# A change to a kernel

A Trainium2 kernel in raw Bass. Each change is traced through the code before it is run; then its result is given, and at the end why.

## The inputs

The reference program's inputs, by name, type and shape:

~~~text
x: float32 [2, 1024, 256]
ctx_1024: float32 [2, 77, 256]
L0_xattn_W_attn: float32 [256, 768]
L0_xattn_b_attn: float32 [768]
L0_xattn_W_proj: float32 [256, 256]
L0_xattn_b_proj: float32 [256]
L0_ffn_W_fc: float32 [1024, 256]
L0_ffn_ln_w: float32 [1024]
L0_ffn_ln_b: float32 [1024]
L0_ffn_W_proj: float32 [256, 1024]
~~~

## The kernel

This version passes the check below. Parts that the changes do not touch are left out, as marked.

~~~python
from contextlib import ExitStack
import concourse.bass as bass
from concourse import mybir
F32 = mybir.dt.float32
BF16 = mybir.dt.bfloat16
F16 = mybir.dt.float16
ALU = mybir.AluOpType
ACT = mybir.ActivationFunctionType
AX = mybir.AxisListType
B, T, D = 2, 1024, 256
MEM = 77
NH, HD = 16, 16
H = 1024
P = 128
KD = D // P
HG = 4
GB = NH // HG
NG = B * GB
S = MEM + T
KB = -(-S // P)
LAST = S - (KB - 1) * P
SP = 1104
CH = 512
NC = B * T // CH
CB = T // CH
TT = CH // P
HJ = H // P
LN_EPS = 1e-5
TERN_EPS = 1e-6
BIG = -1e30
LOWEST = -3.0e38
PAIRS = [(0, 0), (0, 1), (0, 2), (1, 0), (1, 1), (2, 0)]
KR = len(PAIRS) * HD
KM = KR + 3
BLOCKS = [[0, 3, 1, 2, 4], [0, 7, 1, 6, 2, 5, 3, 4, 8]]
STEPS = []
for _c in range(CB):
# ... lines 38 to 41 left out
NS = len(STEPS)
CEND = [max(s for s, st in enumerate(STEPS) if st[0] == c) for c in range(CB)]
DIAG = []
for _c, _j, _col, _tok, _w in STEPS:
    _a, _b = max(_tok, _j * P - MEM), min(_tok + _w, _j * P - MEM + P)
    DIAG.append((_a - _tok, _b - _a) if _b > _a else None)
NDIAG = sum(d is not None for d in DIAG)
UNITS = []
for _c in range(CB):
    _u = []
    for _i in range(_c * TT, (_c + 1) * TT):
        _n = MEM + P * (_i + 1)
        _u += [(_i, _s, _s * CH, min(CH, _n - _s * CH)) for _s in range(-(-_n // CH))]
    _u.sort(key=lambda u: u[3])
    _steps = sorted((n for n, st in enumerate(STEPS) if st[0] == _c), key=lambda n: (-STEPS[n][4], n))
    _steps.remove(CEND[_c])
    _mine = dict(zip(_steps, _u[1:])) | {CEND[_c]: _u[0]}
    UNITS += [_mine[n] for n in sorted(_mine)]
NU = len(UNITS)
assert NU == NS
UA = sum(u[0] < TT for u in UNITS)
MSLOTS = max(u[1] for u in UNITS) + 1
LOADS = len(PAIRS)
PRIME, DMA_PRIME = 1, 16
PB = 4
LAG = 2
def build(nc, x, ctx_in, w_attn, b_attn, w_proj, b_proj, w_fc, ln_w, ln_b, w_out, out):
    q_scr = nc.dram_tensor("q_scr", [NG, HG, HD, 3, T], BF16).ap()
    k_scr = nc.dram_tensor("k_scr", [NG, HG, HD, 3, SP], BF16).ap()
    v_scr = nc.dram_tensor("v_scr", [NG, KB * P, 2 * HG * HD], F32).ap()
    y_scr = nc.dram_tensor("y_scr", [B, GB, P, T], F32).ap()
    m_scr = nc.dram_tensor("m_scr", [3, HG * TT, P], BF16).ap()
# ... lines 74 to 78 left out
    with ExitStack() as es:
        def sb(name, shape, dt=F32):
            return es.enter_context(nc.sbuf_tensor(name, shape, dt))
        def sem(name):
            return es.enter_context(nc.semaphore(name))
        def sems(name, n):
            return [sem(f"{name}{i}") for i in range(n)]
        ps = es.enter_context(nc.psum_tensor("ps", [P, 8, CH], F32))
        ident = sb("ident", [P, P])
        identh = sb("identh", [P, P], BF16)
# ... lines 89 to 104 left out
        stq_m = [sb(f"stq_m{i}", [P, HG, T], BF16) for i in range(2)]
        stk_m = [sb(f"stk_m{i}", [P, HG, SP], BF16) for i in range(2)]
        stq_e = [sb(f"stq_e{i}", [P, HG, T], BF16) for i in range(2)]
        stk_e = [sb(f"stk_e{i}", [P, HG, SP], BF16) for i in range(2)]
        vst = [sb(f"vst{i}", [P, KB, HG, 2 * HD]) for i in range(2)]
        probs = [sb(f"probs{i}", [P, HG, CH]) for i in range(PB)]
        window = sb("window", [P, S], BF16)
        junk = [sb(f"junk{i}", [P, CH], BF16) for i in range(2)]
        mpart = [sb(f"mpart{i}", [P, HG, TT, MSLOTS]) for i in range(CB)]
        negm = sb("negm", [P, HG * TT])
        mres = sb("mres", [P, HG * TT])
        mparts = sb("mparts", [P, 3, HG * TT], BF16)
        mrows = sb("mrows", [3 * HG * TT, P], BF16)
# ... lines 118 to 145 left out
        def room(t, first, shape, dt=F32):
            v = t[:, :, :].rearrange("p a b -> p (a b)").bitcast(F32)
            a, b = shape
            words = a * b // (1 if dt == F32 else 2)
            v = v[:, first:first + words]
            return (v if dt == F32 else v.bitcast(dt)).rearrange("p (a b) -> p a b", b=b)
# ... lines 152 to 173 left out
        dve_w, dve_a, dve_b, pool_own = sem("dve_w"), sem("dve_a"), sem("dve_b"), sem("pool_own")
# ... lines 175 to 184 left out
        r_ready, v_full, v_ready = sem("r_ready"), sem("v_full"), sem("v_ready")
        qk_st, v_st = sems("qk_st", 2 * KD), sems("v_st", TT)
        m_ld = sems("m_ld", 2)
        e_ld = sems("e_ld", 2)
        vs_ld = sems("vs_ld", 2)
        mx_full, mx_read = sems("mx_full", 2), sems("mx_read", 2)
        mp_ready, mt_full, mr_ready = sem("mp_ready"), sem("mt_full"), sem("mr_ready")
        mr_st, mr_ld = sem("mr_st"), sem("mr_ld")
        sc_full, pr_ready, sel_ready = sems("sc_full", 2), sems("pr_ready", 2), sems("sel_ready", 2)
        pv_done = sem("pv_done")
# ... lines 195 to 198 left out
        pj_full, x2_ready, dve_x, x2c_ready = sem("pj_full"), sem("x2_ready"), sem("dve_x"), sem("x2c_ready")
# ... lines 200 to 204 left out
        XT = ps[:, 0:2, :]
        QK = [ps[:, 2, :], ps[:, 3, :], ps[:, 6, :], ps[:, 7, :]]
        VV = [ps[:, 4, 0:D], ps[:, 5, 0:D]]
        CT = ps[:, 6, 0:B * KD * MEM]
        WT = [ps[:, 6, :].bitcast(F16), ps[:, 7, :].bitcast(F16)]
        CC = [ps[:, 0, 0:D], ps[:, 1, 0:D]]
        SC = [ps[:, 0:2, :], ps[:, 2:4, :]]
        MX = [ps[:, 4, :], ps[:, 5, :]]
        ACC = ps[:, 6, :]
        MT = ps[0:3 * HG * TT, 7, 0:P // 2].bitcast(BF16)
        YT = [ps[:, 0:2, :], ps[:, 2:4, :]]
        AT, LN = ps[:, 0:2, :], ps[:, 2:4, :]
        FC = [ps[:, 4, :], ps[:, 5, :]]
        FO = ps[:, 6:8, :]
        block = es.enter_context(nc.Block())
        def not_first(n):
            return not isinstance(n, int) or n > 0
        def prime(eng, value, *signals):
            for signal in signals:
                eng.sem_inc(signal, value)
        def wait_apart(eng, signal, count):
            if not isinstance(count, int):
                count = eng.to_reg(count)
            eng.wait_ge(const_ready, 6)
            eng.wait_ge(signal, count)
        def wait_all(eng, *waits):
            waits = [(sig, count if isinstance(count, int) else eng.to_reg(count)) for sig, count in waits]
            for signal, count in waits:
                eng.wait_ge(signal, count)
        def occ(i, off):
            return i + off // 2
        @block.sync
        def _(sp):
            prime(sp, PRIME, *sc_full)
            def load_x(n):
                if not_first(n):
                    sp.wait_ge(xn_ready, TT * n)
                sp.dma_start(x_a[:, :, :], x_ch[n]).then_inc(x_ld, 16)
# ... lines 243 to 246 left out
            sp.dma_start(bqk[:, :], b_attn[0:2 * D].rearrange("(m p) -> p m", p=P),
                         allow_slow_non_contiguous=True).then_inc(qkvw_ld, 16)
            sp.dma_start(bv[:, :], b_attn[2 * D:3 * D].partition_broadcast(P)).then_inc(qkvw_ld, 16)
            sp.dma_start(raw_fc, w_fc.rearrange("(p j) d -> p j d", j=HJ)).then_inc(fc_ld, 16)
# ... lines 251 to 265 left out
            v_tiles = v_st_view[:, MEM:S].rearrange("b (c i p) g d -> b c i p g d", i=TT, p=P)
            def store_chunk(n, more):
                for m in range(2 * KD):
                    sp.wait_ge(p3_ready, 2 * KD * n + m + 1)
                    dst = (q_tiles if m < KD else k_tiles)[n // CB, n % CB, m % KD]
                    sp.dma_start(dst, parts[m][:, :, :]).then_inc(qk_st[m], 16)
                    if m == 1 and more:
                        load_x(n + 2)
                for tt in range(TT):
                    sp.wait_ge(v_ready, TT * n + tt + 1)
                    sp.dma_start(v_tiles[n // CB, n % CB, tt],
                                 vtile[:, tt, :, :].rearrange("p (g h) d -> p g (h d)", g=GB)).then_inc(v_st[tt], 16)
            def stored(chunks):
                for done in qk_st + v_st:
                    sp.wait_ge(done, 16 * chunks)
            def load_stack(q_dst, k_dst, g, done):
                for r, (qa, ka) in enumerate(PAIRS):
                    rows = slice(r * HD, (r + 1) * HD)
                    sp.dma_start(q_dst[rows, :, :], q_scr[g, :, :, qa, :].rearrange("h d t -> d h t")).then_inc(done, 16)
                    sp.dma_start(k_dst[rows, :, 0:S], k_scr[g, :, :, ka, 0:S].rearrange("h d t -> d h t"))\
                        .then_inc(done, 16)
            def load_values(v_dst, g, done):
                sp.dma_start(v_dst[:, 0:KB - 1, :, :].rearrange("p j h d -> p j (h d)"),
                             v_scr[g, 0:(KB - 1) * P, :].rearrange("(j p) d -> p j d", p=P)).then_inc(done, 16)
                sp.dma_start(v_dst[0:LAST, KB - 1, :, :].rearrange("p h d -> p (h d)"),
                             v_scr[g, (KB - 1) * P:S, :]).then_inc(done, 16)
            def copy_stack(par, loads, *before):
                wait_all(sp, *before, (m_ld[par], 16 * 2 * LOADS * loads))
                sp.dma_start(stq_e[par][0:KR, :, :], stq_m[par][0:KR, :, :]).then_inc(e_ld[par], 16)
                sp.dma_start(stk_e[par][0:KR, :, 0:S], stk_m[par][0:KR, :, 0:S]).then_inc(e_ld[par], 16)
            def place_max_rows(par, c, q):
                sp.wait_ge(mr_ready, q + 1)
                sp.dma_start(m_scr.rearrange("a r t -> (a r) t"), mrows[:, :]).then_inc(mr_st, 16)
                sp.wait_ge(mr_st, 16 * q + 16)
                sp.dma_start(stq_e[par][KR:KM, :, c * CH:(c + 1) * CH],
                             m_scr.rearrange("a (h i) t -> a h (i t)", h=HG)).then_inc(mr_ld, 16)
            with sp.Fori(0, NC - 2) as n:
                store_chunk(n, True)
# ... lines 304 to 311 left out
            load_values(vst[0], 0, vs_ld[0])
            copy_stack(0, 1)
            stored(NC)
            place_max_rows(0, 0, 0)
            def slot(i, u, more_m, more_e):
                g = 2 * i + u
                place_max_rows(u, 1, 2 * g + 1)
                if more_e:
                    copy_stack(1 - u, occ(i, u + 1) + 1, (sc_full[1], PRIME + NS * g))
                if more_m:
                    wait_all(sp, (mx_full[1], 2 * NU * (g + 1)), (e_ld[u], 16 * 2 * (i + 1)))
                    load_stack(stq_m[u], stk_m[u], g + 2, m_ld[u])
                if more_e:
                    sp.wait_ge(pv_done, PB + NS * g)
                    load_values(vst[1 - u], g + 1, vs_ld[1 - u])
                sp.wait_ge(y_ready[0], PRIME + g + 1)
                sp.dma_start(y_scr[g // GB, g % GB, :, 0:CH], ystage[0][:, :]).then_inc(y_st[0], 16)
                if more_e:
                    place_max_rows(1 - u, 0, 2 * g + 2)
                sp.wait_ge(y_ready[1], PRIME + g + 1)
                sp.dma_start(y_scr[g // GB, g % GB, :, CH:T], ystage[1][:, :]).then_inc(y_st[1], 16)
            with sp.Fori(0, NG // 2 - 1) as i:
                slot(i, 0, True, True)
# ... lines 335 to 337 left out
            for c in range(CB):
                sp.wait_ge(y_st[c], DMA_PRIME + 16 * NG)
            y_ch = y_scr.rearrange("b g p (c t) -> b c p g t", c=CB)
            def load(n):
                if not_first(n):
                    sp.wait_ge(yt_full, 2 * n)
                sp.dma_start(yraw[:, :, :], y_ch[n // CB, n % CB]).then_inc(c_ld, 16)
                if not_first(n):
                    sp.wait_ge(xb_ready, n)
                sp.dma_start(x_a[:, :, :], x_ch[n]).then_inc(x3_ld, 16)
            def store(n):
                sp.wait_ge(o_ready, TT * n + TT)
                sp.dma_start(out_ch[n], o_t[:, :, :]).then_inc(o_st, 16)
# ... lines 351 to 359 left out
        def _(pool):
# ... lines 361 to 381 left out
            def token_deviations(n):
                pool.wait_ge(ve_ready, n + 1)
                pool.tensor_tensor(rs[:, :], ve[:, :], nhalf[:, :], ALU.pow).then_inc(rs_ready, 1)
            def third_parts(n):
                for m in range(2 * KD):
                    pool.wait_ge(p2_ready, 2 * KD * n + m + 1)
                    pool.tensor_tensor(parts[m][:, 2, :], resid[m][:, :], parts[m][:, 1, :],
                                       ALU.subtract).then_inc(p3_ready, 1)
# ... lines 390 to 400 left out
            def slot(i, u):
                g = 2 * i + u
                for s, (c, j, col, tok, w) in enumerate(STEPS):
                    if DIAG[s] is None:
                        continue
                    a, dw = DIAG[s]
                    rows = P if j < KB - 1 else LAST
                    for k in range(2):
                        wait_apart(pool, pr_ready[k], PRIME + NS * g + s + 1)
                        part = probs[(NS * u + s) % PB][0:rows, 2 * k:2 * k + 2, a:a + dw]
                        pool.affine_select(out=part, in_=part, compare_op=ALU.is_ge, fill=0.0,
                                           base=tok + a + MEM - P * j, pattern=[[0, 2], [1, dw]],
                                           channel_multiplier=-1).then_inc(sel_ready[k], 1)
# ... lines 414 to 418 left out
            def with_bias(n):
                pool.wait_ge(x3_ld, 16 * n + 16)
                if not_first(n):
                    pool.wait_ge(x2_ready, 2 * n)
                pool.tensor_tensor(xb[:, :, :], x_a[:, :, :],
                                   bpr[:, :].rearrange("p (o d) -> p o d", o=1).to_broadcast([P, TT, D]),
                                   ALU.add).then_inc(xb_ready, 1)
            def deviations(n):
                pool.wait_ge(ve3, n + 1)
                pool.tensor_tensor(rs[:, :], ve[:, :], nhalf[:, :], ALU.pow).then_inc(rs3, 1)
            def hidden_deviations(n, pair):
                pool.wait_ge(ve4, 2 * n + pair + 1)
                pool.tensor_tensor(rs_h[pair][:, :], ve_h[pair][:, :], nhalf[:, 0:2], ALU.pow).then_inc(rs4, 1)
            def squares(n):
                for j in range(HG):
                    pool.wait_ge(gel_ready, HJ * n + j + 1)
                    pool.tensor_tensor(sq[0][:, j, :], gel[j], gel[j], ALU.mult).then_inc(sq_ready[0], 1)
            def with_c2(n):
                if not_first(n):
                    pool.wait_ge(o_ready, TT * n)
                pool.tensor_tensor(x2c[:, :, :], x2[:, :, :],
                                   c2[:, :].rearrange("p (o d) -> p o d", o=1).to_broadcast([P, TT, D]),
                                   ALU.add).then_inc(x2c_ready, 1)
# ... lines 442 to 455 left out
        def _(act):
# ... lines 457 to 460 left out
            def turned_chunk(n):
                act.wait_ge(xT_full, n + 1)
                if not_first(n):
                    act.wait_ge(v_full, TT * n)
                for k in range(KD):
                    act.activation(xnT[:, k, :], XT[:, k, :], ACT.Copy).then_inc(xT_evac, 1)
            def first_parts(n):
                for m in range(2 * KD):
                    act.wait_ge(qk_full, 2 * KD * n + m + 1)
                    if not_first(n):
                        act.wait_ge(qk_st[m], 16 * n)
                    act.activation(parts[m][:, 0, :], QK[m], ACT.Identity, bias=bqk[:, m:m + 1]).then_inc(p1_ready, 1)
# ... lines 473 to 489 left out
            def slot(i, u):
                g = 2 * i + u
                def save(c):
                    act.wait_ge(pv_done, PB + NS * g + CEND[c] + 1)
                    act.wait_ge(y_st[c], DMA_PRIME + 16 * g)
                    act.activation(ystage[c][:, :], ACC, ACT.Copy).then_inc(y_ready[c], 1)
                for s, (c, j, col, tok, w) in enumerate(STEPS):
                    rows = P if j < KB - 1 else LAST
                    for k in range(2):
                        act.wait_ge(sc_full[k], PRIME + NS * g + s + 1)
                        act.wait_ge(pv_done, NS * g + s + 1)
                        act.activation(probs[(NS * u + s) % PB][0:rows, 2 * k:2 * k + 2, 0:w], SC[k][0:rows, :, 0:w],
                                       ACT.Exp, scale=HD ** -0.5).then_inc(pr_ready[k], 1)
                    if s == CEND[0] + LAG:
                        save(0)
                save(1)
# ... lines 506 to 508 left out
            with act.Fori(0, NC) as n:
# ... lines 510 to 518 left out
                for j in range(HG, HJ):
                    act.wait_ge(gel_ready, HJ * n + j + 1)
                    act.activation(sq[1][:, j % HG, :], gel[j], ACT.Square).then_inc(sq_ready[1], 1)
        @block.vector
        def _(dve):
            prime(dve, DMA_PRIME, o_st)
            own = [0]
            def chain(ins, signal=dve_w):
                own[0] += 1
                ins.then_inc(signal, 1)
                dve.wait_ge(signal, own[0])
            for par in range(2):
                dve.memset(stk_e[par][KR:KM, :, :], 1.0).then_inc(ones_ready, 1)
            dve.wait_ge(ctx_ld, 16 * B)
            dve.tensor_copy(vctx[:, :, :, 0:HD], ctx_t[:, :, :].rearrange("p b (h d) -> p b h d", d=HD))\
# ... lines 534 to 538 left out
            def token_statistics(n):
                dve.wait_ge(x_ld, 16 * n + 16)
                for tt in range(TT):
                    dve.bn_stats(stats[:, tt, :], x_a[:, tt, :]).then_inc(dve_a, 1)
                wait_apart(dve, dve_a, 2 * TT * n + TT)
                for tt in range(TT):
                    dve.bn_aggr(mv[:, tt, :], stats[:, tt, :]).then_inc(dve_a, 1)
                dve.wait_ge(dve_a, 2 * TT * n + 2 * TT)
                dve.tensor_scalar(ve[:, :], mv[:, :, 1], LN_EPS, None, ALU.add).then_inc(ve_ready, 1)
            def normalise_tokens(n):
                dve.wait_ge(rs_ready, n + 1)
                if not_first(n):
                    dve.wait_ge(xT_full, n)
                for tt in range(TT):
                    dve.tensor_scalar(xn[:, tt, :], x_a[:, tt, :], mv[:, tt, 0:1], rs[:, tt:tt + 1],
                                      ALU.subtract, ALU.mult).then_inc(xn_ready, 1)
            def second_parts(n, tiles):
                for m in tiles:
                    dve.wait_ge(p1_ready, 2 * KD * n + m + 1)
                    if not_first(n):
                        dve.wait_ge(p3_ready, 2 * KD * (n - 1) + m + 1)
                    dve.scalar_tensor_tensor(resid[m][:, :], QK[m], bqk[:, m:m + 1], parts[m][:, 0, :],
                                             ALU.add, ALU.subtract).then_inc(r_ready, 1)
                    dve.wait_ge(r_ready, 2 * KD * n + m + 1)
                    dve.tensor_copy(parts[m][:, 1, :], resid[m][:, :]).then_inc(p2_ready, 1)
            def value_tiles(n):
                for tt in range(TT):
                    dve.wait_ge(v_full, TT * n + tt + 1)
                    if not_first(n):
                        dve.wait_ge(v_st[tt], 16 * n)
                    dve.tensor_tensor(vtile[:, tt, :, 0:HD], VV[tt % 2].rearrange("p (h d) -> p h d", d=HD),
                                      bv[:, :].rearrange("p (h d) -> p h d", d=HD), ALU.add).then_inc(v_ready, 1)
            def absolute_sums():
                dve.wait_ge(fc_ld, 16)
                dve.tensor_reduce(gam[:, 0:1], raw_fc, AX.XY, ALU.add, apply_absolute_value=True).then_inc(abs_ready, 1)
                dve.wait_ge(wo_ld, 16)
                dve.tensor_reduce(gam[:, 1:2], raw_out, AX.XY, ALU.add, apply_absolute_value=True)\
                    .then_inc(abs_ready, 1)
            def ternarise():
                dve.wait_ge(gam_full, 1)
                chain(dve.tensor_scalar(gam[:, 2:4], VV[0][:, 0:2], TERN_EPS, 0.5, ALU.add, ALU.mult))
                chain(dve.tensor_scalar(gam[:, 4:6], gam[:, 2:4], -1.0, None, ALU.mult))
                for which, (raw, dst) in enumerate(((raw_fc, tern_fcv), (raw_out, tern_outv))):
                    r2 = raw.rearrange("p a b -> p (a b)")
                    chain(dve.tensor_scalar(tern_a, r2, gam[:, 4 + which:5 + which], None, ALU.is_lt))
                    dve.scalar_tensor_tensor(dst.rearrange("p a b -> p (a b)"), r2, gam[:, 2 + which:3 + which],
                                             tern_a, ALU.is_gt, ALU.subtract).then_inc(tern_ready, 1)
                    dve.wait_ge(tern_ready, which + 1)
            token_statistics(0)
            normalise_tokens(0)
# ... lines 589 to 605 left out
            def unit(G, nu):
                qi, slot_, key, w = UNITS[nu]
                c, ti = qi // TT, qi % TT
                start = S - (MEM + P * (qi + 1)) + key
                for h in range(HG):
                    use = 2 * NU * G + 2 * nu + h // 2
                    wait_apart(dve, mx_full[h % 2], use + 1)
                    dve.tensor_tensor_reduce(junk[h % 2][:, 0:w], MX[h % 2][:, 0:w], window[:, start:start + w], 1.0, LOWEST,
                                             ALU.add, ALU.max, mpart[c][:, h, ti, slot_:slot_ + 1])\
                        .then_inc(mx_read[h % 2], 1)
            def split_max(G, c):
                q = CB * G + c
                done = 2 * NU * G + 2 * (UA if c == 0 else NU)
                dve.wait_ge(mx_read[0], done)
                dve.wait_ge(mx_read[1], done)
                dve.tensor_reduce(negm[:, :], mpart[c][:, :, :, :], AX.X, ALU.max, negate=True).then_inc(dve_b, 1)
                dve.wait_ge(dve_b, 4 * q + 1)
                dve.wait_ge(mt_full, q)
                dve.tensor_copy(mparts[:, 0, :], negm[:, :]).then_inc(dve_b, 1)
                dve.wait_ge(dve_b, 4 * q + 2)
                dve.tensor_tensor(mres[:, :], negm[:, :], mparts[:, 0, :], ALU.subtract).then_inc(dve_b, 1)
                dve.wait_ge(dve_b, 4 * q + 3)
                dve.tensor_copy(mparts[:, 1, :], mres[:, :]).then_inc(dve_b, 1)
                dve.wait_ge(dve_b, 4 * q + 4)
                dve.tensor_tensor(mparts[:, 2, :], mres[:, :], mparts[:, 1, :], ALU.subtract).then_inc(mp_ready, 1)
            def rows_out(q):
                dve.wait_ge(mt_full, q + 1)
                dve.wait_ge(mr_st, 16 * q)
                dve.tensor_copy(mrows[:, :], MT).then_inc(mr_ready, 1)
            def max_pass(G, first_rows):
                for nu in range(NU):
                    unit(G, nu)
                    if nu == 0 and first_rows is not None:
                        rows_out(first_rows)
                    if nu == UA - 1:
                        split_max(G, 0)
                    if nu == UA + 1:
                        rows_out(CB * G)
                split_max(G, 1)
            dve.wait_ge(const_ready, 6)
            dve.wait_ge(ones_ready, 6)
            max_pass(0, None)
            with dve.Fori(0, NG // 2 - 1) as i:
                for u in range(2):
                    max_pass(2 * i + u + 1, CB * (2 * i + u) + 1)
            max_pass(NG - 1, CB * (NG - 2) + 1)
            rows_out(CB * (NG - 1) + 1)
            def normalise(n):
                for pair in range(2):
                    tiles = slice(2 * pair, 2 * pair + 2)
                    dve.wait_ge(yt_full, 2 * n + pair + 1)
                    y4 = YT[pair].rearrange("p t (h r) -> p (t h) r", r=2 * HD)
                    dve.reciprocal(rden[pair][:, :], y4[:, :, HD]).then_inc(dve_y, 1)
                    dve.wait_ge(dve_y, 2 * n + pair + 1)
                    dve.tensor_tensor(yn[:, tiles, :].rearrange("p t (h d) -> p (t h) d", d=HD), y4[:, :, 0:HD],
                                      rden[pair][:, :].rearrange("p (h o) -> p h o", o=1).to_broadcast([P, 2 * NH, HD]),
                                      ALU.mult).then_inc(yn_ready, 1)
            def second_norm(n):
# ... lines 664 to 666 left out
                for pair in range(2):
                    tiles = slice(2 * pair, 2 * pair + 2)
                    dve.wait_ge(pj_full, 2 * n + pair + 1)
                    dve.tensor_tensor(x2[:, tiles, :], FC[pair].rearrange("p (t d) -> p t d", d=D), xb[:, tiles, :],
                                      ALU.add).then_inc(x2_ready, 1)
                    dve.wait_ge(x2_ready, 2 * n + pair + 1)
                    for tt in range(2 * pair, 2 * pair + 2):
                        dve.bn_stats(stats[:, tt, :], x2[:, tt, :]).then_inc(dve_x, 1)
                wait_apart(dve, dve_x, 2 * TT * n + TT)
                for tt in range(TT):
                    dve.bn_aggr(mv[:, tt, :], stats[:, tt, :]).then_inc(dve_x, 1)
                dve.wait_ge(dve_x, 2 * TT * n + 2 * TT)
                dve.tensor_scalar(ve[:, :], mv[:, :, 1], LN_EPS, None, ALU.add).then_inc(ve3, 1)
                dve.wait_ge(rs3, n + 1)
                for tt in range(TT):
                    dve.tensor_scalar(xn[:, tt, :], x2[:, tt, :], mv[:, tt, 0:1], rs[:, tt:tt + 1],
                                      ALU.subtract, ALU.mult).then_inc(xn3, 1)
            def low_parts(n):
                for k in range(KD):
                    dve.wait_ge(hi_ready, KD * n + k + 1)
                    dve.tensor_tensor(lo[:, k, :], LN[:, k, :], hi[:, k, :], ALU.subtract).then_inc(lo_ready, 1)
            def sum_squares(n, half):
                dve.wait_ge(sq_ready[half], HG * n + HG)
                dve.tensor_reduce((ssq, ssq2)[half][:, :], sq[half][:, :, :].rearrange("p j t -> p t j"), AX.X,
                                  ALU.add).then_inc(ssq_ready, 1)
            def finish(n, pair):
                if pair == 0:
# ... lines 694 to 700 left out
                dve.scalar_tensor_tensor(t1[:, 0, :], c1[:, :], moments[pair][:, 0, 0:1], FO[:, 0, 0:D],
                                         ALU.mult, ALU.add).then_inc(dve_e, 1)
                dve.wait_ge(dve_e, own_base + 2)
                dve.scalar_tensor_tensor(ve_h[pair][:, :], moments[pair][:, :, 1], LN_EPS, msq[pair][:, :],
# ... lines 705 to 731 left out
        def _(pe):
# ... lines 733 to 741 left out
            def turn_chunk(n):
                for tt in range(TT):
                    pe.wait_ge(xn_ready, TT * n + tt + 1)
                    for k in range(KD):
                        ins = pe.transpose(XT[:, k, tt * P:(tt + 1) * P], xn[:, tt, k * P:(k + 1) * P], ident[:, :])
                ins.then_inc(xT_full, 1)
            def queries_keys(n):
                pe.wait_ge(xT_evac, KD * n + KD)
                for m in range(2 * KD):
                    if not_first(n):
                        pe.wait_ge(r_ready, 2 * KD * (n - 1) + m + 1)
                    for k in range(KD):
                        ins = pe.matmul(QK[m], wqkv[:, k, m * P:(m + 1) * P], xnT[:, k, :],
                                        start=(k == 0), stop=(k == KD - 1))
                    ins.then_inc(qk_full, 1)
            def values(n, tiles):
                for tt in tiles:
                    if not_first(n) or tt >= 2:
                        pe.wait_ge(v_ready, TT * n + tt - 1)
                    for k in range(KD):
                        ins = pe.matmul(VV[tt % 2], xnT[:, k, tt * P:(tt + 1) * P], wqkv[:, k, 2 * D:3 * D],
                                        start=(k == 0), stop=(k == KD - 1))
                    ins.then_inc(v_full, 1)
            def turn_weights():
                for r in range(2 * KD):
                    k = r % KD
                    pe.wait_ge(tern_ready, 1 + (r >= KD))
                    if r < 2:
                        pe.wait_ge(r_ready, 2 * KD)
                    else:
                        pe.wait_ge(wt_read, r - 1)
                    for j in range(HJ):
                        src = tern_fcv[:, j, k * P:(k + 1) * P] if r < KD else tern_outv[:, k, j:H:HJ]
                        ins = pe.transpose(WT[r % 2][:, j * P:(j + 1) * P], src, identt[:, :])
                    ins.then_inc(wt_full, 1)
            def fold_norm():
                pe.wait_ge(w2_ready, 2)
                for which in range(2):
                    for j in range(HJ):
                        lhs, rhs = (ones[:, :], w2[:, j, 0:D]) if which == 0 else (lnb_wide[:, j, :], wT[:, j, :])
                        ins = pe.matmul(CC[which], lhs, rhs, start=(j == 0), stop=(j == HJ - 1))
                    ins.then_inc(cc_full, 1)
# ... lines 784 to 786 left out
            pe.wait_ge(abs_ready, 2)
            pe.matmul(VV[0][:, 0:2], mean_w[:, :], gam[:, 0:2], start=True, stop=True).then_inc(gam_full, 1)
            turn_weights()
            values(0, range(TT))
# ... lines 791 to 794 left out
                turn_chunk(n + 1)
            queries_keys(NC - 1)
            values(NC - 1, range(TT))
            def max_heads(G, par, nu, heads):
                qi, slot_, key, w = UNITS[nu]
                for h in heads:
                    use = 2 * NU * G + 2 * nu + h // 2
                    pe.wait_ge(mx_read[h % 2], use)
                    ins = pe.matmul(MX[h % 2][:, 0:w], stq_m[par][0:KR, h, qi * P:(qi + 1) * P],
                                    stk_m[par][0:KR, h, key:key + w], start=True, stop=True)
                    ins.then_inc(mx_full[h % 2], 1)
            def turn_rows(q):
                pe.wait_ge(mr_ready, q)
                wait_apart(pe, mp_ready, q + 1)
                pe.transpose(MT, mparts[:, :, :].rearrange("p a r -> p (a r)"), identh[:, :]).then_inc(mt_full, 1)
            def slot(i, u, more):
                g = 2 * i + u
                pe.wait_ge(e_ld[u], 16 * 2 * (i + 1))
                pe.wait_ge(vs_ld[u], 16 * 2 * (i + 1))
                if more:
                    pe.wait_ge(m_ld[1 - u], 16 * 2 * LOADS * (occ(i, u + 1) + 1))
                def pv(s):
                    c, j, col, tok, w = STEPS[s]
                    rows = P if j < KB - 1 else LAST
                    if j == 0:
                        pe.wait_ge(y_ready[1 - c], PRIME + g + c)
                    for h in range(HG):
                        if h % 2 == 0:
                            if DIAG[s] is None:
                                pe.wait_ge(pr_ready[h // 2], PRIME + NS * g + s + 1)
                            else:
                                done = sum(d is not None for d in DIAG[:s + 1])
                                pe.wait_ge(sel_ready[h // 2], NDIAG * g + done)
                        ins = pe.matmul(ACC[32 * h:32 * h + 32, col:col + w], vst[u][0:rows, j, h, :],
                                        probs[(NS * u + s) % PB][0:rows, h, 0:w], start=(j == 0),
                                        stop=(s == CEND[c]), skip_group_check=True)
                    ins.then_inc(pv_done, 1)
                for s, (c, j, col, tok, w) in enumerate(STEPS):
                    rows = P if j < KB - 1 else LAST
                    if j == 0:
                        pe.wait_ge(mr_ld, 16 * (CB * g + c + 1))
                    for k in range(2):
                        pe.wait_ge(pr_ready[k], PRIME + NS * g + s)
                        for h in (2 * k, 2 * k + 1):
                            ins = pe.matmul(SC[k][0:rows, h % 2, 0:w], stk_e[u][0:KM, h, j * P:j * P + rows],
                                            stq_e[u][0:KM, h, tok:tok + w], start=True, stop=True)
                        ins.then_inc(sc_full[k], 1)
                        if k == 1 and s >= LAG:
                            pv(s - LAG)
                        if more:
                            max_heads(g + 1, 1 - u, s, (2 * k, 2 * k + 1))
                    if s == 0:
                        turn_rows(CB * g + 1)
                    if s == UA + 1 and more:
                        turn_rows(CB * g + 2)
                for s in range(NS - LAG, NS):
                    pv(s)
            pe.wait_ge(m_ld[0], 16 * 2 * LOADS)
            pe.wait_ge(v_ready, TT * NC)
            for nu in range(NU):
                max_heads(0, 0, nu, range(HG))
                if nu == UA + 1:
                    turn_rows(0)
                if nu == UA + 2:
                    fold_norm()
            pe.wait_ge(cc_read, 2)
# ... lines 861 to 866 left out
            pe.wait_ge(late_ld, 32)
            pe.wait_ge(y_ready[1], PRIME + NG)
            def turn_attention(n):
                pe.wait_ge(c_ld, 16 * n + 16)
                if not_first(n):
                    pe.wait_ge(lo_ready, KD * n)
                for tt in range(TT):
                    for gg in range(GB):
                        ins = pe.transpose(YT[tt // 2][:, tt % 2, gg * P:(gg + 1) * P],
                                           yraw[:, gg, tt * P:(tt + 1) * P], ident[:, :])
                    if tt % 2 == 1:
                        ins.then_inc(yt_full, 1)
            def turn_features(n):
                for tt in range(TT):
                    if tt % 2 == 0:
                        pe.wait_ge(yn_ready, 2 * n + tt // 2 + 1)
                    for k in range(KD):
                        ins = pe.transpose(AT[:, k, tt * P:(tt + 1) * P], yn[:, tt, k * P:(k + 1) * P], ident[:, :])
                ins.then_inc(at_full, 1)
            def project(n):
                pe.wait_ge(ynT_ready, KD * n + KD)
                if not_first(n):
                    pe.wait_ge(gel_ready, HJ * n)
                for tt in range(TT):
                    for k in range(KD):
                        ins = pe.matmul(FC[tt // 2][:, (tt % 2) * D:(tt % 2 + 1) * D], ynT[:, k, tt * P:(tt + 1) * P],
                                        wpr[:, k, :], start=(k == 0), stop=(k == KD - 1), skip_group_check=True)
                    if tt % 2 == 1:
                        ins.then_inc(pj_full, 1)
            def turn_norm(n):
                for tt in range(TT):
                    pe.wait_ge(xn3, TT * n + tt + 1)
                    for k in range(KD):
                        ins = pe.transpose(LN[:, k, tt * P:(tt + 1) * P], xn[:, tt, k * P:(k + 1) * P], ident[:, :])
                ins.then_inc(ln_full, 1)
            def hidden(n):
                pe.wait_ge(hi_ready, KD * n + KD)
                pe.wait_ge(lo_ready, KD * n + KD)
                for j in range(HJ):
                    if j >= 2:
                        pe.wait_ge(gel_ready, HJ * n + j - 1)
                    for k in range(KD):
                        for part in (hi, lo):
                            ins = pe.matmul(FC[j % 2], fcT[:, k, j, :], part[:, k, :],
                                            start=(k == 0 and part is hi), stop=(k == KD - 1 and part is lo))
                    ins.then_inc(fc_full, 1)
            def second(n, tt):
                if tt == 0:
                    pe.wait_ge(gel_ready, HJ * n + HJ)
                if tt % 2 == 0:
                    pe.wait_ge(fo_read, PRIME + 2 * n + tt // 2)
                for j in range(HJ):
                    pe.matmul(FO[:, tt % 2, 0:D + 1], gel[j][:, tt * P:(tt + 1) * P], w2[:, j, 0:D + 1],
                              start=(j == 0), stop=(j == HJ - 1), skip_group_check=True)
            def mean_squares(n, pair):
                if pair == 0:
                    pe.wait_ge(ssq_ready, 2 * n + 2)
                for t in range(2):
                    tt = 2 * pair + t
                    for half, part in enumerate((ssq, ssq2)):
                        ins = pe.matmul(FO[:, t, D + 1:D + 2], part[:, tt * P:(tt + 1) * P], w2[:, 0, D:D + 1],
                                        start=False, stop=(half == 1), skip_group_check=True)
                ins.then_inc(fo_full, 1)
# ... lines 930 to 950 left out
_INS = ["x", "ctx_1024", "L0_xattn_W_attn", "L0_xattn_b_attn", "L0_xattn_W_proj", "L0_xattn_b_proj",
        "L0_ffn_W_fc", "L0_ffn_ln_w", "L0_ffn_ln_b", "L0_ffn_W_proj"]
def kernel(**inputs):
# ... lines 954 to 959 left out
    for name in _INS:
        a = _np.ascontiguousarray(inputs[name])
        arrays[f"in_{name}"] = a
        args.append(nc.dram_tensor(f"in_{name}", a.shape, _mybir.dt.from_np(a.dtype), kind="ExternalInput").ap())
    args.append(nc.dram_tensor("out_0", (B, T, D), F32, kind="ExternalOutput").ap())
# ... lines 965 to 968 left out
~~~

## The check

Each version is built for the chip and then run in the instruction-level simulator with its race detector on. The run must end, and the outputs must be finite and agree with the reference within bounds. A version can fail by a data race, a semaphore race, a deadlock, NaN or inf, wrong values, a read of memory that it has not written, or a refusal by the build. The simulator fills memory that was never written with NaN and refuses most reads of bytes that still belong to an earlier tile.

## Change 1, to the kernel above

~~~diff
--- before.py
+++ after.py
@@ -52,16 +52,22 @@
     for _i in range(_c * TT, (_c + 1) * TT):
         _n = MEM + P * (_i + 1)
         _u += [(_i, _s, _s * CH, min(CH, _n - _s * CH)) for _s in range(-(-_n // CH))]
-    _u.sort(key=lambda u: u[3])
+    _u.sort(key=lambda u: -u[3])
     _steps = sorted((n for n, st in enumerate(STEPS) if st[0] == _c), key=lambda n: (-STEPS[n][4], n))
-    _steps.remove(CEND[_c])
-    _mine = dict(zip(_steps, _u[1:])) | {CEND[_c]: _u[0]}
+    _mine = dict(zip(_steps, _u))
     UNITS += [_mine[n] for n in sorted(_mine)]
 NU = len(UNITS)
 assert NU == NS
 UA = sum(u[0] < TT for u in UNITS)
 MSLOTS = max(u[1] for u in UNITS) + 1
 LOADS = len(PAIRS)
+MXB = 3
+ROWS_AT = (0, UA + 1)
+ITEMS = HG * NU + 2
+def item(nu, h):
+    return HG * nu + h + sum(nu > at for at in ROWS_AT)
+def rows_item(which):
+    return HG * (ROWS_AT[which] + 1) + which
 PRIME, DMA_PRIME = 1, 16
 PB = 4
 LAG = 2
@@ -187,8 +193,7 @@
         m_ld = sems("m_ld", 2)
         e_ld = sems("e_ld", 2)
         vs_ld = sems("vs_ld", 2)
-        mx_full, mx_read = sems("mx_full", 2), sems("mx_read", 2)
-        mp_ready, mt_full, mr_ready = sem("mp_ready"), sem("mt_full"), sem("mr_ready")
+        mx_full, mx_read, mp_ready = sem("mx_full"), sem("mx_read"), sem("mp_ready")
         mr_st, mr_ld = sem("mr_st"), sem("mr_ld")
         sc_full, pr_ready, sel_ready = sems("sc_full", 2), sems("pr_ready", 2), sems("sel_ready", 2)
         pv_done = sem("pv_done")
@@ -209,9 +214,9 @@
         WT = [ps[:, 6, :].bitcast(F16), ps[:, 7, :].bitcast(F16)]
         CC = [ps[:, 0, 0:D], ps[:, 1, 0:D]]
         SC = [ps[:, 0:2, :], ps[:, 2:4, :]]
-        MX = [ps[:, 4, :], ps[:, 5, :]]
+        MX = [ps[:, b, :] for b in (4, 5, 7)]
         ACC = ps[:, 6, :]
-        MT = ps[0:3 * HG * TT, 7, 0:P // 2].bitcast(BF16)
+        MT = [mx[0:3 * HG * TT, 0:P // 2].bitcast(BF16) for mx in MX]
         YT = [ps[:, 0:2, :], ps[:, 2:4, :]]
         AT, LN = ps[:, 0:2, :], ps[:, 2:4, :]
         FC = [ps[:, 4, :], ps[:, 5, :]]
@@ -222,11 +227,18 @@
         def prime(eng, value, *signals):
             for signal in signals:
                 eng.sem_inc(signal, value)
-        def wait_apart(eng, signal, count):
-            if not isinstance(count, int):
-                count = eng.to_reg(count)
+        def wait_apart(eng, *waits):
+            waits = [(signal, count if isinstance(count, int) else eng.to_reg(count)) for signal, count in waits]
             eng.wait_ge(const_ready, 6)
-            eng.wait_ge(signal, count)
+            for signal, count in waits:
+                eng.wait_ge(signal, count)
+        def items_before(g, local):
+            return ITEMS * (g + 1) + local - 1
+        def bank_free(g, local):
+            earlier = local - MXB
+            if earlier >= 0:
+                return items_before(g, earlier) + 1
+            return items_before(g - 1, max(k for k in range(ITEMS) if k % MXB == local % MXB)) + 1
         def wait_all(eng, *waits):
             waits = [(sig, count if isinstance(count, int) else eng.to_reg(count)) for sig, count in waits]
             for signal, count in waits:
@@ -293,8 +305,8 @@
                 wait_all(sp, *before, (m_ld[par], 16 * 2 * LOADS * loads))
                 sp.dma_start(stq_e[par][0:KR, :, :], stq_m[par][0:KR, :, :]).then_inc(e_ld[par], 16)
                 sp.dma_start(stk_e[par][0:KR, :, 0:S], stk_m[par][0:KR, :, 0:S]).then_inc(e_ld[par], 16)
-            def place_max_rows(par, c, q):
-                sp.wait_ge(mr_ready, q + 1)
+            def place_max_rows(par, c, q, g):
+                sp.wait_ge(mx_read, items_before(g, rows_item(1 - c)) + 1)
                 sp.dma_start(m_scr.rearrange("a r t -> (a r) t"), mrows[:, :]).then_inc(mr_st, 16)
                 sp.wait_ge(mr_st, 16 * q + 16)
                 sp.dma_start(stq_e[par][KR:KM, :, c * CH:(c + 1) * CH],
@@ -312,14 +324,14 @@
             load_values(vst[0], 0, vs_ld[0])
             copy_stack(0, 1)
             stored(NC)
-            place_max_rows(0, 0, 0)
+            place_max_rows(0, 0, 0, -1)
             def slot(i, u, more_m, more_e):
                 g = 2 * i + u
-                place_max_rows(u, 1, 2 * g + 1)
+                place_max_rows(u, 1, 2 * g + 1, g)
                 if more_e:
                     copy_stack(1 - u, occ(i, u + 1) + 1, (sc_full[1], PRIME + NS * g))
                 if more_m:
-                    wait_all(sp, (mx_full[1], 2 * NU * (g + 1)), (e_ld[u], 16 * 2 * (i + 1)))
+                    wait_all(sp, (mx_full, items_before(g, 0)), (e_ld[u], 16 * 2 * (i + 1)))
                     load_stack(stq_m[u], stk_m[u], g + 2, m_ld[u])
                 if more_e:
                     sp.wait_ge(pv_done, PB + NS * g)
@@ -327,7 +339,7 @@
                 sp.wait_ge(y_ready[0], PRIME + g + 1)
                 sp.dma_start(y_scr[g // GB, g % GB, :, 0:CH], ystage[0][:, :]).then_inc(y_st[0], 16)
                 if more_e:
-                    place_max_rows(1 - u, 0, 2 * g + 2)
+                    place_max_rows(1 - u, 0, 2 * g + 2, g)
                 sp.wait_ge(y_ready[1], PRIME + g + 1)
                 sp.dma_start(y_scr[g // GB, g % GB, :, CH:T], ystage[1][:, :]).then_inc(y_st[1], 16)
             with sp.Fori(0, NG // 2 - 1) as i:
@@ -406,7 +418,7 @@
                     a, dw = DIAG[s]
                     rows = P if j < KB - 1 else LAST
                     for k in range(2):
-                        wait_apart(pool, pr_ready[k], PRIME + NS * g + s + 1)
+                        wait_apart(pool, (pr_ready[k], PRIME + NS * g + s + 1))
                         part = probs[(NS * u + s) % PB][0:rows, 2 * k:2 * k + 2, a:a + dw]
                         pool.affine_select(out=part, in_=part, compare_op=ALU.is_ge, fill=0.0,
                                            base=tok + a + MEM - P * j, pattern=[[0, 2], [1, dw]],
@@ -540,7 +552,7 @@
                 dve.wait_ge(x_ld, 16 * n + 16)
                 for tt in range(TT):
                     dve.bn_stats(stats[:, tt, :], x_a[:, tt, :]).then_inc(dve_a, 1)
-                wait_apart(dve, dve_a, 2 * TT * n + TT)
+                wait_apart(dve, (dve_a, 2 * TT * n + TT))
                 for tt in range(TT):
                     dve.bn_aggr(mv[:, tt, :], stats[:, tt, :]).then_inc(dve_a, 1)
                 dve.wait_ge(dve_a, 2 * TT * n + 2 * TT)
@@ -608,19 +620,16 @@
                 c, ti = qi // TT, qi % TT
                 start = S - (MEM + P * (qi + 1)) + key
                 for h in range(HG):
-                    use = 2 * NU * G + 2 * nu + h // 2
-                    wait_apart(dve, mx_full[h % 2], use + 1)
-                    dve.tensor_tensor_reduce(junk[h % 2][:, 0:w], MX[h % 2][:, 0:w], window[:, start:start + w], 1.0, LOWEST,
-                                             ALU.add, ALU.max, mpart[c][:, h, ti, slot_:slot_ + 1])\
-                        .then_inc(mx_read[h % 2], 1)
+                    local = item(nu, h)
+                    wait_apart(dve, (mx_full, items_before(G - 1, local) + 1))
+                    dve.tensor_tensor_reduce(junk[h % 2][:, 0:w], MX[local % MXB][:, 0:w], window[:, start:start + w],
+                                             1.0, LOWEST, ALU.add, ALU.max, mpart[c][:, h, ti, slot_:slot_ + 1])\
+                        .then_inc(mx_read, 1)
             def split_max(G, c):
                 q = CB * G + c
-                done = 2 * NU * G + 2 * (UA if c == 0 else NU)
-                dve.wait_ge(mx_read[0], done)
-                dve.wait_ge(mx_read[1], done)
+                dve.wait_ge(mx_read, items_before(G - 1, item((UA if c == 0 else NU) - 1, HG - 1)) + 1)
                 dve.tensor_reduce(negm[:, :], mpart[c][:, :, :, :], AX.X, ALU.max, negate=True).then_inc(dve_b, 1)
                 dve.wait_ge(dve_b, 4 * q + 1)
-                dve.wait_ge(mt_full, q)
                 dve.tensor_copy(mparts[:, 0, :], negm[:, :]).then_inc(dve_b, 1)
                 dve.wait_ge(dve_b, 4 * q + 2)
                 dve.tensor_tensor(mres[:, :], negm[:, :], mparts[:, 0, :], ALU.subtract).then_inc(dve_b, 1)
@@ -628,19 +637,20 @@
                 dve.tensor_copy(mparts[:, 1, :], mres[:, :]).then_inc(dve_b, 1)
                 dve.wait_ge(dve_b, 4 * q + 4)
                 dve.tensor_tensor(mparts[:, 2, :], mres[:, :], mparts[:, 1, :], ALU.subtract).then_inc(mp_ready, 1)
-            def rows_out(q):
-                dve.wait_ge(mt_full, q + 1)
-                dve.wait_ge(mr_st, 16 * q)
-                dve.tensor_copy(mrows[:, :], MT).then_inc(mr_ready, 1)
+            def rows_out(q, which, g):
+                dve.wait_ge(mx_full, items_before(g, rows_item(which)) + 1)
+                if not_first(q):
+                    dve.wait_ge(mr_st, 16 * q)
+                dve.tensor_copy(mrows[:, :], MT[rows_item(which) % MXB]).then_inc(mx_read, 1)
             def max_pass(G, first_rows):
                 for nu in range(NU):
                     unit(G, nu)
-                    if nu == 0 and first_rows is not None:
-                        rows_out(first_rows)
+                    if nu == ROWS_AT[0] and first_rows is not None:
+                        rows_out(first_rows, 0, G - 1)
                     if nu == UA - 1:
                         split_max(G, 0)
-                    if nu == UA + 1:
-                        rows_out(CB * G)
+                    if nu == ROWS_AT[1]:
+                        rows_out(CB * G, 1, G - 1)
                 split_max(G, 1)
             dve.wait_ge(const_ready, 6)
             dve.wait_ge(ones_ready, 6)
@@ -649,7 +659,7 @@
                 for u in range(2):
                     max_pass(2 * i + u + 1, CB * (2 * i + u) + 1)
             max_pass(NG - 1, CB * (NG - 2) + 1)
-            rows_out(CB * (NG - 1) + 1)
+            rows_out(CB * (NG - 1) + 1, 0, NG - 1)
             def normalise(n):
                 for pair in range(2):
                     tiles = slice(2 * pair, 2 * pair + 2)
@@ -672,7 +682,7 @@
                     dve.wait_ge(x2_ready, 2 * n + pair + 1)
                     for tt in range(2 * pair, 2 * pair + 2):
                         dve.bn_stats(stats[:, tt, :], x2[:, tt, :]).then_inc(dve_x, 1)
-                wait_apart(dve, dve_x, 2 * TT * n + TT)
+                wait_apart(dve, (dve_x, 2 * TT * n + TT))
                 for tt in range(TT):
                     dve.bn_aggr(mv[:, tt, :], stats[:, tt, :]).then_inc(dve_x, 1)
                 dve.wait_ge(dve_x, 2 * TT * n + 2 * TT)
@@ -795,18 +805,21 @@
                 turn_chunk(n + 1)
             queries_keys(NC - 1)
             values(NC - 1, range(TT))
-            def max_heads(G, par, nu, heads):
+            def bank_wait(g, local):
+                free = bank_free(g, local)
+                if not isinstance(free, int) or free > 0:
+                    pe.wait_ge(mx_read, free)
+            def max_head(G, par, nu, h):
                 qi, slot_, key, w = UNITS[nu]
-                for h in heads:
-                    use = 2 * NU * G + 2 * nu + h // 2
-                    pe.wait_ge(mx_read[h % 2], use)
-                    ins = pe.matmul(MX[h % 2][:, 0:w], stq_m[par][0:KR, h, qi * P:(qi + 1) * P],
-                                    stk_m[par][0:KR, h, key:key + w], start=True, stop=True)
-                    ins.then_inc(mx_full[h % 2], 1)
-            def turn_rows(q):
-                pe.wait_ge(mr_ready, q)
-                wait_apart(pe, mp_ready, q + 1)
-                pe.transpose(MT, mparts[:, :, :].rearrange("p a r -> p (a r)"), identh[:, :]).then_inc(mt_full, 1)
+                local = item(nu, h)
+                bank_wait(G - 1, local)
+                pe.matmul(MX[local % MXB][:, 0:w], stq_m[par][0:KR, h, qi * P:(qi + 1) * P],
+                          stk_m[par][0:KR, h, key:key + w], start=True, stop=True).then_inc(mx_full, 1)
+            def turn_rows(q, which, g):
+                local = rows_item(which)
+                wait_apart(pe, (mx_read, bank_free(g, local)), (mp_ready, q + 1))
+                pe.transpose(MT[local % MXB], mparts[:, :, :].rearrange("p a r -> p (a r)"), identh[:, :])\
+                    .then_inc(mx_full, 1)
             def slot(i, u, more):
                 g = 2 * i + u
                 pe.wait_ge(e_ld[u], 16 * 2 * (i + 1))
@@ -833,28 +846,33 @@
                     rows = P if j < KB - 1 else LAST
                     if j == 0:
                         pe.wait_ge(mr_ld, 16 * (CB * g + c + 1))
+                    if more:
+                        max_head(g + 1, 1 - u, s, 0)
                     for k in range(2):
                         pe.wait_ge(pr_ready[k], PRIME + NS * g + s)
                         for h in (2 * k, 2 * k + 1):
                             ins = pe.matmul(SC[k][0:rows, h % 2, 0:w], stk_e[u][0:KM, h, j * P:j * P + rows],
                                             stq_e[u][0:KM, h, tok:tok + w], start=True, stop=True)
+                            if h == 2 and more:
+                                max_head(g + 1, 1 - u, s, 2)
                         ins.then_inc(sc_full[k], 1)
-                        if k == 1 and s >= LAG:
-                            pv(s - LAG)
                         if more:
-                            max_heads(g + 1, 1 - u, s, (2 * k, 2 * k + 1))
-                    if s == 0:
-                        turn_rows(CB * g + 1)
-                    if s == UA + 1 and more:
-                        turn_rows(CB * g + 2)
+                            max_head(g + 1, 1 - u, s, 2 * k + 1)
+                    if s >= LAG:
+                        pv(s - LAG)
+                    if s == ROWS_AT[0]:
+                        turn_rows(CB * g + 1, 0, g)
+                    if s == ROWS_AT[1] and more:
+                        turn_rows(CB * g + 2, 1, g)
                 for s in range(NS - LAG, NS):
                     pv(s)
             pe.wait_ge(m_ld[0], 16 * 2 * LOADS)
             pe.wait_ge(v_ready, TT * NC)
             for nu in range(NU):
-                max_heads(0, 0, nu, range(HG))
-                if nu == UA + 1:
-                    turn_rows(0)
+                for h in range(HG):
+                    max_head(0, 0, nu, h)
+                if nu == ROWS_AT[1]:
+                    turn_rows(0, 1, -1)
                 if nu == UA + 2:
                     fold_norm()
             pe.wait_ge(cc_read, 2)
~~~

### Trace

1. Hunks in order.
 - Unit table: widths now sorted descending and zipped straight onto steps. New `MXB`, `ROWS_AT`, `ITEMS`, `item`, `rows_item`.
 - Semaphores: pairs `mx_full[2]`, `mx_read[2]` become single ones; `mt_full`, `mr_ready` go.
 - PSUM: `MX` now holds banks 4, 5, 7; `MT` is a view of each of them.
 - Helpers: `wait_apart` takes several waits; new `items_before`, `bank_free`.
 - SP: `place_max_rows` waits on `mx_read`; the `load_stack` wait uses one `mx_full`.
 - Pool and two DVE places: `wait_apart` call syntax only.
 - DVE: `unit`, `split_max`, `rows_out`, `max_pass` use item numbers.
 - PE: `max_head` singly, `turn_rows` on a rotating bank, score and maximum matmuls interleaved, `pv` moved later in the step, prologue reworked.

2. Constants. S = 1101, KB = 9, TT = 4, NG = 8. Chunk 0 units: token tiles 0, 1, 2 have keys 205, 333, 461, one unit each; tile 3 has 589, two units (512 and 77). UA = 5. Chunk 1 tiles give 2, 2, 2, 3 units, nine in all. NU = 14, equal to 5 + 9 steps. The zip pairs five with five and nine with nine, so no unit is dropped. MSLOTS stays 3.

3. Numbering. `ROWS_AT` = (0, 6), ITEMS = 58. item(0,h) = 0..3; `rows_item(0)` = 4; item(1,0) = 5; item(6,3) = 28; `rows_item(1)` = 29; item(7,0) = 30; item(13,3) = 57. The numbers are dense and distinct. Banks: item 4 uses `MX[1]` (bank 5), item 29 uses `MX[2]` (bank 7).

4. Does PE issue in item order in a slot? `max_head(...,0)` comes first; k=0 ends with head 1; in k=1 `if h == 2 and more` gives head 2, then head 3 after the score matmul. After that `pv`, then `turn_rows` at s = 0 as item 4 and at s = 6 as item 29. DVE follows the same order: `unit(G, 0)`, `rows_out(..., 0, ...)`, and so on. The `ins` that carries `sc_full` is still the score matmul, since `max_head` does not assign the outer `ins`. Orders agree.

5. `items_before(g, local)` = `ITEMS * (g + 1) + local - 1`. Is it right in a middle pass? The prologue pass (g = -1) issues no item 4, because only `if nu == ROWS_AT[1]: turn_rows(0, 1, -1)` is there. It therefore has 57 items. items_before(0, 0) = 57, correct; items_before(0, 5) = 62 = 57 + 5, correct. For g = 0..6 the constant -1 is exact.

6. The same formula in the prologue, g = -1. For local 5 and above, `local - 1` is right: item 5 is preceded by 0..3, four items. For locals 0..3 nothing has been omitted yet, so the true count is local, but the formula gives -1, 0, 1, 2. DVE's wait in `unit(0, 0)` is `items_before(G - 1, local) + 1`, which is 0 for head 0, 1 for head 1, 2 for head 2, 3 for head 3. Each should be one larger. Could the semaphore start above zero? `mx_full` is a fresh single semaphore; the diff shows no prime of it. A prime of the old list would not survive the change of type, and the passing code waited `use + 1` from zero. So `mx_full >= 0` holds at once.

7. Follow head 0. DVE passes `const_ready >= 6`, `ones_ready >= 6` and `mx_full >= 0`, then reads `MX[0][:, 0:w]`, bank 4. The matmul that writes it is PE's first `max_head`, after `m_ld[0] >= 16 * 2 * LOADS` and `v_ready >= TT * NC`. `v_ready` orders DVE's earlier `value_tiles` before that matmul, but not this later read. On the PE side `bank_free(-1, 0)` takes the other branch: items_before(-2, 57) + 1 = -1, and `if not isinstance(free, int) or free > 0` skips the wait. Neither direction is ordered.

8. The effect continues through the first trips. Item 3 shares bank 4 with item 0: bank_free(-1, 3) = items_before(-1, 0) + 1 = 0, skipped, so PE may write item 3 while DVE reads item 0. Item 5 (bank 7) waits `mx_read >= 2` although item 2 is the third read. Item 6 waits 3 although item 3 is the fourth. Head 1's wait of 1 is met by item 0's matmul alone, so its bank-5 read can run beside item 1's matmul. The Trainium skill, on PSUM, states that a TensorE write and a VectorE read of one bank and quadrant in the same cycle raise a collision error; the hardware does not arbitrate.

9. What does the premature read find? Bank 4 held `VV[0]`, columns 0..255. If the first unit is 512 wide, columns 256..511 may never have been written. The step widths and some prologue lines are left out, so this remains possible only.

10. The last slot, g = 7 with `more` false. PE still runs `if s == ROWS_AT[0]: turn_rows(CB * g + 1, 0, g)`. bank_free(7, 4) = items_before(7, 1) + 1 = 464 + 1 - 1 + 1 = 465. Items that exist by then: 57 + 7 × 58 = 463, as pass 8's heads 0..3 are never issued. `mx_read` ends at 463 before this item, so `mx_read >= 465` is never met. The DVE `rows_out(..., 0, NG - 1)` wants `mx_full >= 468`, and SP's `place_max_rows` wants `mx_read >= 468`. The slot call itself is in left-out lines, but `rows_out(CB * (NG - 1) + 1, 0, NG - 1)` is printed. This is a hang at the tail, if the run gets there.

11. Remaining places. `rows_out` dropped nothing needed for `mrows`: `mr_st >= 16 * q` orders the previous store. `split_max` dropped `mt_full >= q`: for c = 0 its wait on item(4,3) = 20 follows rows item 4 in DVE's own `mx_read` order. For c = 1 item 57 follows item 29. So the earlier transpose has finished reading `mparts`. Bank 7's earlier users, `QK[3]` and `WT[1]`, are apart: `v_ready >= TT * NC` follows the last reads of `QK[3]`, and the `WT` reads are in partly left-out lines. The transposes into banks 5 and 7 have bf16 output of bf16 input, 24... 48 rows, unit step and even length, so legal.

12. Weighing. Two faults stand. The off-by-one for locals 0..3 of the prologue pass is met in group 0, on every schedule: DVE's bank-4 read and PE's bank-4 writes have no order between them. The hang in the last slot is also certain but comes seven groups later. A read of unwritten columns would come with the same unordered read. The forecast is a data race on PSUM in the first maximum pass.

Verdict before the run: it fails with a data race (chance of passing: 2 in 100).

### Result

The version failed with a data race.

~~~text
PsumBankConflict: PSUM bank conflict (core 0): PE WRITE(ps) and the earlier DVE READ(ps) both use PSUM bank 4, partitions 0-31, and nothing orders them: the earlier instruction is DVE instruction #114 and engine PE is only synchronized with DVE instructions through #113.
Prior Instruction I-1552 : DVE TENSOR_TENSOR_REDUCE_ADD_MAX wait:S[mx_full]>=0 out=[dt.bfloat16@junk0_set:[[512, 128], [1, 512]], dt.float32@mpart0_set+9:[[48, 128], [1, 1]]] in=[dt.float32@ps_set+2048:[[4096, 128], [1, 512]], dt.bfloat16@window_set+512:[[1101, 128], [1, 512]], -300000000000000000000000000000000000000, 1] isa_opcode=174 verify=True op_name=TENSOR_TENSOR_REDUCE_ADD_MAX rd1_en=True subdim=0 shape=CustomDveShape.TTSS imm2=0.0 row=1 perf_max=0 stateful=False 
Current Instruction I-3036 :  PE Matmult wait:S[v_ready]>=16 out=[dt.float32@ps_set+2048:[[4096, 128], [1, 512]]] in=[dt.bfloat16@stk_m0_set:[[4416, 96], [1, 512]], dt.bfloat16@stq_m0_set+384:[[4096, 96], [1, 128]]] start_tensor_calc=True stop_tensor_calc=True tile_size=(128, 128) tile_position=(0, 0)  update:S[mx_full]++1
~~~

## Trying a fix

Steps 6 to 8 found this: the DVE read with `wait:S[mx_full]>=0`, and PE's item 0 on bank 4, gated only by `v_ready`. `items_before` must count 0 to 3 before the first heads. Step 10's last slot needs 463, and a `bank_free` naming an issued item.

~~~diff
--- before.py
+++ after.py
@@ -234,8 +234,13 @@
                 eng.wait_ge(signal, count)
         def items_before(g, local):
+            if isinstance(g, int):
+                if g == -1 and local < rows_item(0):
+                    return local
+                if g == NG - 1:
+                    return ITEMS * NG - 1
             return ITEMS * (g + 1) + local - 1
         def bank_free(g, local):
             earlier = local - MXB
-            if earlier >= 0:
+            if earlier >= 0 and not (isinstance(g, int) and g == NG - 1):
                 return items_before(g, earlier) + 1
             return items_before(g - 1, max(k for k in range(ITEMS) if k % MXB == local % MXB)) + 1
~~~

DVE's first read now waits for `mx_full >= 1`, and item 3 waits for `mx_read >= 1`; later prologue counts follow. In the last slot the transpose waits for 461 of the 463 reads, and its read and the DMA wait for 464. The main risk is that the left-out last slot calls may not pass a plain integer `g`, which would leave the tail hang. An unprinted earlier reader of bank 7 is a smaller risk, since PE was synchronised through DVE #113. Chance of passing: 85 in 100.

The patched version failed with a data race.

~~~text
RaceCondition: Single-core race (core 0)
WRITE(junk0) without proper synchronization with prior op WRITE(junk0) which is DVE instruction #114, but this WRITE is only synchronized with DVE instructions through #113.
Prior Instruction I-1552 : DVE TENSOR_TENSOR_REDUCE_ADD_MAX wait:S[mx_full]>=1 out=[dt.bfloat16@junk0_set:[[512, 128], [1, 512]], dt.float32@mpart0_set+9:[[48, 128], [1, 1]]] in=[dt.float32@ps_set+2048:[[4096, 128], [1, 512]], dt.bfloat16@window_set+512:[[1101, 128], [1, 512]], -300000000000000000000000000000000000000, 1] isa_opcode=174 verify=True op_name=TENSOR_TENSOR_REDUCE_ADD_MAX rd1_en=True subdim=0 shape=CustomDveShape.TTSS imm2=0.0 row=1 perf_max=0 stateful=False 
[cut]
~~~

### A second try, on top of the first

The first fault is gone: DVE #114 now waits for `mx_full >= 1`. Another that it hid shows. The message is cut, but names a second write of `junk0`, synchronised only through #113. `unit` writes `junk[h % 2]` for heads 0 and 2, items 0 and 2. Formerly item use+1 of a bank waited for `mx_read[h % 2] >= use`, so two banks and two junk tiles turned together. With `MXB = 3`, item 2 goes to bank 7 and its `bank_wait` is skipped; later items cover only the item three back, whereas junk repeats after two. A repair can make DVE wait for the writer two items back. A third junk tile would also match the banks, but needs SBUF whose use is partly unprinted. The wait needs none, and covers both tiles in every pass.

~~~diff
--- before.py
+++ after.py
@@ -627,5 +627,9 @@
                 for h in range(HG):
                     local = item(nu, h)
-                    wait_apart(dve, (mx_full, items_before(G - 1, local) + 1))
+                    waits = [(mx_full, items_before(G - 1, local) + 1)]
+                    settled = items_before(G - 1, local) - 1
+                    if not_first(settled):
+                        waits.append((mx_read, settled))
+                    wait_apart(dve, *waits)
                     dve.tensor_tensor_reduce(junk[h % 2][:, 0:w], MX[local % MXB][:, 0:w], window[:, start:start + w],
                                              1.0, LOWEST, ALU.add, ALU.max, mpart[c][:, h, ti, slot_:slot_ + 1])\
~~~

Item 2 now waits for one finished read, item 5 for three, and the next pass's item 0 for 56 of 57, so each junk tile's previous write is complete. Where a rows item stands between, the count still reaches the head before it. DVE waits only for its own earlier instructions, so no cycle arises. Risks are a second register per wait in the loop, the integer `g` of the last slot, and another ordering that the old pair of semaphores supplied. Chance of passing: 82 in 100.

The patched version passed the check.

The pass bears out both repairs together and the plain integer `g` in the last slot; the patched version was not run on a chip. The first repair was run without the second and met the `junk0` race; the second was not run without the first. It cures the race, the tail count and the `junk` order. It leaves at most two reduces outstanding, and after a rows item the count can cover one item more than `junk` needs. Where the first try says "gated only by `v_ready`", PE also waits for `m_ld[0]`.

## Why change 1 failed

A running count gives order only if its value includes the very increment that the reader needs. The code gives the arithmetic, the message the missing order. Before the change each bank of `MX` had its own pair of semaphores, with no item left out of their counts: DVE waited for `use + 1` on `mx_full[h % 2]`, and PE for `use` on `mx_read[h % 2]`.

The run that followed showed a rule of the check: in raw Bass, two DVE writes of the same bytes need more order between them than their place in that engine's queue. The old pair gave it by accident, because bank and `junk` tile were both picked by `h % 2`, so PE's wait for the bank also covered the tile's last write. With three banks and two tiles it no longer did.

A chip can be harmed by the first fault: the maximum can be taken from stale PSUM, and the Trainium skill's PSUM page makes an overlapping TensorE write and VectorE read of one bank and quadrant a collision that is not arbitrated. No printed line reads `junk`, so the second fault shows no wrong output in the printed code.

The trace in hindsight. The forecast was right. Step 6 decided it, with waits of 0, 1, 2, 3 for heads 0 to 3, and step 7 named the pair that the message names. The result settles step 9's doubt about width: the first unit is 512 wide.

Step 11 is false in "24... 48 rows": `3*HG*TT` is 48.

Step 10's hang rests partly on the left-out last slot call. Its arithmetic stands (465 wanted, 463 reached), but the failing version stopped before it. The patched version ran to the end: there `bank_free(7, 4)` is 461 and `rows_out` wants 464.

The trace did not examine `junk[h % 2]`, two buffers under three rotating banks. The second run showed that the checker objects once the first fault is gone.

To carry over. When one running count replaces several semaphores and a pass leaves out an item, compute the wait value for the items before the omission as well as after it; a wait of 0, or one too small, lets a reader run before its writer. When the number of banks changes, check also every other buffer whose reuse the old rotation ordered.
